# A change to a kernel

A Trainium2 kernel in raw Bass. Each change is traced through the code before it is run; then its result is given, and at the end why.

## The inputs

The reference program's inputs, by name, type and shape:

~~~text
L0_attn_q: float32 [8, 512, 256]
L0_attn_k: float32 [1, 1024, 256]
L0_attn_v: float32 [1, 1024, 256]
L0_attn_scale_factor: float32 [1]
L0_attn_dropout_p: float32 [1]
L0_ffn_Wfc_s: float32 [256, 1024]
L0_ffn_bfc_s: float32 [1024]
L0_ffn_Wproj_s: float32 [1024, 256]
L0_ffn_bproj_s: float32 [256]
L0_ffn_Wr: float32 [256, 8]
L0_ffn_Wfc: float32 [8, 256, 1024]
L0_ffn_bfc: float32 [8, 1024]
L0_ffn_Wproj: float32 [8, 1024, 256]
L0_ffn_bproj: float32 [8, 256]
~~~

## The kernel

This version passes the check below. Parts that the changes do not touch are left out, as marked.

~~~python
from contextlib import ExitStack, contextmanager
import concourse.bass as bass
from concourse import mybir
TOKENS, D = 4096, 256
BATCH, QLEN, KEYS = 8, 512, 1024
HID, EXPERTS, TOP = 1024, 8, 2
P = 128
TILE = 256
SUB = TILE // P
DC = D // P
HC = HID // P
BANKS = 4
SHARED = TOKENS // TILE
UNIT = 64
UNIT_SHIFT = 6
UNITS = (TOKENS * TOP + EXPERTS * (UNIT - 1)) // UNIT
HALVES, QUARTERS = EXPERTS, EXPERTS - 1
FULLS = (UNITS - 2 * HALVES - QUARTERS) // 4
SMALL = HALVES + QUARTERS
ROUTED = FULLS + SMALL
Q0, MIXED = 2 * HALVES, 2 * SMALL
KINDS = ((0, 0, FULLS, TILE), (1, FULLS, FULLS + HALVES, P), (2, FULLS + HALVES, ROUTED, UNIT))
CAP = TOKENS + P
SPARE = EXPERTS * CAP
QT = TOKENS // P
KC = KEYS // P
KH = KC // 2
WS = 256.0
EPS = 1e-5
ROW = 2 * D
ROWX = ROW + 4
QUADS = 4
QW = ROW // QUADS
NA = 8
R0 = NA
S3 = NA + ROUTED
GATHERS = 4
WARM = 31
X_LOADS = ((0, 1), (1, 1), (2, 2), (4, 4), (8, 4), (12, 4))
def size_of(j):
    if j % 2 == 0 or j >= MIXED:
        return TILE
    return P if j < Q0 else UNIT
def moe_attention_block(nc, q, k, v, wfc_s, bfc_s, wproj_s, bproj_s, wr, wfc, bfc, wproj, bproj, out):
    f32, f16 = mybir.dt.float32, mybir.dt.float16
    i32, u32 = mybir.dt.int32, mybir.dt.uint32
    ALU = mybir.AluOpType
    ACT = mybir.ActivationFunctionType
    AX = mybir.AxisListType.X
# ... lines 50 to 58 left out
    def dram(name, shape, dt):
        return nc.dram_tensor(name, shape, dt, kind="Internal").ap()
# ... lines 61 to 68 left out
    with ctx:
        def sb(name, shape, dt):
            return ctx.enter_context(nc.sbuf_tensor(name, shape, dt))
        def sem(name):
            return ctx.enter_context(nc.semaphore(name))
        def sem2(name):
            return [sem(name + "_even"), sem(name + "_odd")]
        def sb2(name, shape, dt):
            return [sb(name + str(n), shape, dt) for n in range(2)]
        ident_h = sb("ident_h", [P, P], f16)
        ident_f = sb("ident_f", [P, P], f32)
        before = sb("before", [P, P], f16)
# ... lines 81 to 89 left out
        acc = sb("acc", [P, QT, D], f32)
        x_t = sb("x_t", [P, SHARED, 2 * DC, TILE], f16)
        stats = sb("stats", [P, SUB, 6], f32)
        mean_var = sb2("mean_var", [P, SUB, 2], f32)
# ... lines 94 to 175 left out
        ps_h = ctx.enter_context(nc.psum_tensor("ps_h", [P, BANKS * 512], f32))
        ps_v = ctx.enter_context(nc.psum_tensor("ps_v", [P, 1024], f32))
        ps_t = ctx.enter_context(nc.psum_tensor("ps_t", [P, 1024], f32))
        ps_y = [ps_v[:, a * 512:a * 512 + D] for a in range(2)]
        tr16 = ps_t[:, 0:512].bitcast(f16)
        misc = ps_t[:, 512:1024]
        side = [ps_v[:, a * 512:(a + 1) * 512] for a in range(2)]
        side16 = [t.bitcast(f16) for t in side]
        def lg_ps(bank):
            return bank[:, 0:SUB * 2 * EXPERTS]
        def rk_ps(bank):
            return bank[:, 32:32 + SUB * EXPERTS]
        cn_ps = side[0][:, 48:48 + EXPERTS]
        bt_ps = misc[:, 128:128 + EXPERTS * HC + HC]
        s_const = sem("s_const")
        s_bias_in = sem("s_bias_in")
        s_wr_in = sem("s_wr_in")
        s_bpj_in = sem("s_bpj_in")
        s_x_in = [sem(f"s_x_in{n}") for n in range(len(X_LOADS))]
        s_row_out = sem2("s_row_out")
        s_wproj_in = sem("s_wproj_in")
        s_w_in = [sem(f"s_w_in{n}") for n in range(4)]
        s_w_out = [sem(f"s_w_out{n}") for n in range(4)]
        s_bt_out = sem("s_bt_out")
        s_scat = sem2("s_scat")
        s_y_out = sem("s_y_out")
        s_pad = sem("s_pad")
        s_xs_in = sem2("s_xs_in")
        s_wfc_in = sem2("s_wfc_in")
        s_bfc_in = sem2("s_bfc_in")
        s_wpj_in = sem2("s_wpj_in")
        s_bpjx_in = sem2("s_bpjx_in")
        s_kv_in = sem2("s_kv_in")
        s_sc_in = sem2("s_sc_in")
        s_gat = [sem(f"s_gat{n}") for n in range(GATHERS)]
        s_out = sem("s_out")
        s_iota = sem("s_iota")
        s_bt_tr = sem("s_bt_tr")
        s_bt = sem("s_bt")
        s_wr = sem("s_wr")
        s_w0_in = sem2("s_w0_in")
        s_w0_hi = sem2("s_w0_hi")
        s_w0_lo = sem2("s_w0_lo")
        s_w1_hi = sem("s_w1_hi")
        s_warm = sem("s_warm")
        s_lna = sem("s_lna")
        s_rstd = sem("s_rstd")
        s_xn = sem("s_xn")
        s_x0_hi = sem("s_x0_hi")
        s_x0_lo = sem("s_x0_lo")
        s_hl = sem("s_hl")
        s_bias = sem("s_bias")
        s_tr = sem("s_tr")
        s_xt = sem("s_xt")
        s_logit = sem("s_logit")
        s_ra = sem("s_ra")
        s_rank = sem("s_rank")
        s_rb = sem("s_rb")
        s_msum0 = sem("s_msum0")
        s_count = sem("s_count")
        s_table = sem("s_table")
        s_tail = sem2("s_tail")
        s_to = sem("s_to")
        s_row_tail = sem("s_row_tail")
        s_bias_e = sem("s_bias_e")
        s_wsc = sem("s_wsc")
        s_whi = sem("s_whi")
        s_wlo = sem("s_wlo")
        s_mm1 = sem("s_mm1")
        s_gelu = sem("s_gelu")
        s_hhi = sem("s_hhi")
        s_hlo = sem("s_hlo")
        s_mm2 = sem("s_mm2")
        s_ev = sem("s_ev")
        s_back = sem("s_back")
        s_kv_hi = sem("s_kv_hi")
        s_kv_lo = sem("s_kv_lo")
        s_k_out = sem2("s_k_out")
        s_k_in = sem2("s_k_in")
        s_k_t = sem("s_k_t")
        s_gexp = sem("s_gexp")
        s_gate = sem("s_gate")
        s_tr2 = sem("s_tr2")
        s_xt2 = sem("s_xt2")
        s_qk = sem("s_qk")
        s_mul = sem("s_mul")
        s_nm = sem("s_nm")
        s_exp = sem("s_exp")
        s_inv = sem("s_inv")
        s_pt = sem("s_pt")
        s_phi = sem("s_phi")
        s_plo = sem("s_plo")
        s_pv = sem("s_pv")
        s_gated = sem("s_gated")
        s_fin = sem("s_fin")
        LNA, RA, RB, TABLE = 5, 9, 6, 50
        CONSTS = 19
        COUNT_READ, PAD_ROWS = 5, 6
        def chain(eng, s, start):
            at = [start]
            def settle():
                wait_ge(eng, s, at[0])
            def link(ins, wait=False):
                ins.then_inc(s, 1)
                at[0] = at[0] + 1
                if wait:
                    settle()
            return link, settle
        def wait_ge(eng, s, value):
            eng.wait_ge(s, value)
            eng.nop(nofuse=True)
        @contextmanager
        def pairs(eng, first, end):
            with eng.Fori(0, (end - first) // 2) as m:
                yield eng.snap(m * 2 + first)
        def nth(n, par, each=16):
            return (n - par) * (each // 2) + each
        def rows(ap, first, n):
            return ap[ds(first, n), :].rearrange("(a p) d -> p a d", p=P)
        JOBS = 2 * EXPERTS
        SLOW = 10
        def scale_slot(n):
            return 2 * n if n < SLOW else 2 * SLOW + (n - SLOW) + (n - SLOW) // 3
        def hi_slot(n):
            return 2 * n + 1 if n < SLOW else scale_slot(n)
        def lo_slot(n, half):
            return 2 * n + 2 + half if n < SLOW else scale_slot(n) + 2
        LATE = list(range(NA * SUB, QT)) + list(range(NA * SUB))
        SUMS = (range(0, 5), range(5, 10), range(10, 15), range(15, 20), range(20, 24), range(24, 28), range(28, 32), ())
        def scattered(j, par, mixed):
            if mixed:
                return j * 24 + par * 8
            return j * 32 - 16 * SMALL
        def x_half(i, hl):
            return x_split[i % 3][:, :, 0:ROW].rearrange("p a (f h c) -> p h a f c", h=2, c=DC)[:, hl]
        def k_half(h, hl):
            return k_split[h].rearrange("p k (f h c) -> p h k f c", h=2, c=DC)[:, hl]
        def k_rowwise(h):
            return prob[h][:, :].rearrange("p (k c f) -> p k f c", k=KH, c=DC)
        def by_chunk(t):
            return t[:, :, :].rearrange("p a (c f) -> p a f c", c=DC)
        HH = HID // 2
        def half_cols(w, h, at=0):
            return w[:, at:at + DC * HID].rearrange("p (c n) -> p c n", c=DC)[:, :, h * HH:(h + 1) * HH]
        block = ctx.enter_context(nc.Block())
        @block.sync
        def _(sp):
            def load_x(n):
                first, count = X_LOADS[n]
                sp.dma_start(acc[:, first * SUB:(first + count) * SUB, :], rows(x_rows, first * TILE, count * TILE)
                             ).then_inc(s_x_in[n], 16)
# ... lines 327 to 344 left out
            def store_job(n):
                wait_ge(sp, s_wlo, 2 * (n + 2))
                if n < EXPERTS:
                    dst = wpack[n * P:(n + 1) * P, 0:4096]
                else:
                    dst = wpack[(n - EXPERTS) * P:(n - EXPERTS + 1) * P, 4096:8192]
                sp.dma_start(dst, splits[n % 4]).then_inc(s_w_out[n % 4], 16)
            def store_row(i):
                par = i % 2
                wait_ge(sp, s_xn, 2 * i + 2)
                sp.dma_start(key_scale[i:i + 1, :], xn[par][0:1, :, :].rearrange("p a d -> p (a d)")
                             ).then_inc(s_row_out[par], 16)
            def load_scale(b):
                for par in range(2):
                    wait_ge(sp, s_row_out[par], 16 * (b + 1))
                if b >= 2:
                    wait_ge(sp, s_mul, 4 * (b - 1))
                src = key_scale[2 * b:2 * b + 2, :].rearrange("r n -> (r n)")
                sp.dma_start(scale_b[b % 2][:, :], src.partition_broadcast(P)).then_inc(s_sc_in[b % 2], 16)
# ... lines 364 to 416 left out
            def expert_of(j):
                return sp.value_load(tab_e[0:1, ds(j, 1)], min_val=0, max_val=EXPERTS - 1)
# ... lines 419 to 429 left out
                def load():
                    sp.dma_start(w_fc[par][:, :], wpack[ds(e * P, P), 0:4096]).then_inc(s_wfc_in[par], 16)
                    if not first:
                        wait_ge(sp, s_gelu, BANKS * (R0 + j - 1))
                    sp.dma_start(b_fc[par][:, :], bfct_d[:, ds(e * HC, HC)]).then_inc(s_bfc_in[par], 16)
# ... lines 435 to 449 left out
                def load():
                    sp.dma_start(w_pj[par][:, :], wpack[ds(e * P, P), 4096:8192]).then_inc(s_wpj_in[par], 16)
                    if not first:
                        wait_ge(sp, s_ev, 2 * (R0 + j - 1))
                    sp.dma_start(b_pj[par][:, :], bias_e[ds(e, 1), :].rearrange("e n -> (e n)").partition_broadcast(P)
                                 ).then_inc(s_bpjx_in[par], 16)
# ... lines 456 to 464 left out
            def load_slots(j, par, n, first=False):
                if not first:
                    wait_ge(sp, s_xt2, j - 1)
                r = sp.value_load(tab_x[0:1, ds(j, 1)], min_val=0, max_val=SPARE)
                sp.reg_mov(row_at[par], r)
                for qd in range(QUADS if first else QUADS // 2):
                    src = slots_x[ds(r, n), qd * QW:(qd + 1) * QW].rearrange("(b t) f -> t b f", t=32)
                    sp.dma_start(x_quad[par][qd * 32:(qd + 1) * 32, 0:n // 32, :], src).then_inc(s_xs_in[par], 16)
            def load_tail(j, par, n, first=False):
                if not first:
                    wait_ge(sp, s_to, j - 1)
                r = sp.snap(row_was, min_val=0, max_val=SPARE)
                p = min(n, P)
                sp.dma_start(tail[par][0:p, 0:n // p, :].bitcast(f16),
                             slots_x[ds(r, n), ROW:].rearrange("(a p) d -> p a d", p=p)).then_inc(s_tail[par], 16)
# ... lines 480 to 519 left out
            def body2(j, par, slots=None, this=TILE):
                sp.reg_mov(row_was, row_at[par])
                if j is not LAST:
                    load_fc(j + 1, 1 - par)
                if slots is not None:
                    load_slots(j + 2, par, slots)
                load_pj(j, par, first=isinstance(j, int) and j == 1)
                load_tail(j, par, this, first=isinstance(j, int) and j == 1)
            LAST = ROUTED - 1
# ... lines 529 to 545 left out
            def load_y(p):
                u, n = LATE[p], p % GATHERS
                if p >= GATHERS:
                    wait_ge(sp, s_gated, 2 * (p - GATHERS) + 2)
                sp.dma_start(y_rows[:, n, :, :],
                             tokens_y[u * P * TOP:(u + 1) * P * TOP, :].rearrange("(p k) d -> p k d", k=TOP)
                             ).then_inc(s_gat[n], 16)
            def store_out(u):
                sp.dma_start(out_rows[u * P:(u + 1) * P, :], acc[:, u, :]).then_inc(s_out, 16)
# ... lines 555 to 602 left out
            def inv_std(i):
                par = i % 2
                wait_ge(pool, s_lna, (i + 1) * LNA)
                g.tensor_tensor(rstd[par][:, :], var_eps[par][:, :], neg_half[:, :], ALU.pow).then_inc(s_rstd, 1)
            def split_w_lo(m, piece):
                src, dst = stages[(m - 2) % 4], splits[(m - 2) % 4]
                if piece == 0:
                    wait_ge(pool, s_whi, m)
                at = piece * 1024
                g.tensor_tensor(dst[:, 2048 + at:3072 + at], src[:, at:at + 1024], dst[:, at:at + 1024],
                                ALU.subtract).then_inc(s_wlo, 1)
            def row_ends(i):
                wait_ge(pool, s_rb, (i + 1) * RB)
                for a in range(SUB):
                    end = x_split[i % 3][:, a, ROW:].bitcast(f32)
                    g.tensor_copy(end[:, 0:1], exp_all[:, (i * SUB + a) * TOP:(i * SUB + a) * TOP + 1]).then_inc(s_row_tail, 1)
                    g.tensor_copy(end[:, 1:2], token_2[:, i * SUB + a:i * SUB + a + 1]).then_inc(s_row_tail, 1)
                wait_ge(pool, s_row_tail, 2 * SUB * (i + 1))
            def send_rows(i, subs=range(SUB)):
                par = i % 2
                for a in subs:
                    for kk in range(TOP):
                        c = a * TOP + kk
                        g.indirect_dma_start(slots_x, bass.IndirectOffsetOnAxis(ap=pos_i[par][:, c:c + 1], axis=0),
                                             x_split[i % 3][:, a, :], None).then_inc(s_scat[par], 16)
            def scatter(i):
                row_ends(i)
                send_rows(i)
# ... lines 631 to 656 left out
            def scatter_y(j, par, n=TILE, mixed=False, first=False):
                wait_ge(pool, s_to, j + 1)
                wait_ge(pool, s_ev, 2 * (R0 + j) + 2)
                p = min(n, P)
                for a in range(n // p):
                    if not first or a:
                        wait_ge(pool, s_y_out, scattered(j, par, mixed) + 16 * a)
                    g.indirect_dma_start(tokens_y, bass.IndirectOffsetOnAxis(ap=to_i[par][0:p, a:a + 1], axis=0),
                                         y_sb[par][0:p, a, :], None).then_inc(s_y_out, 16)
# ... lines 666 to 678 left out
        def _(act):
            def scale_w(m):
                src = stages[(m - 2) % 4]
                act.wait_ge(s_w_in[(m - 2) % 4], 16 * ((m - 2) // 4 + 1))
                nc.scalar.mul(src, src, WS).then_inc(s_wsc, 1)
            def split_w_hi(m):
                n = m - 2
                src, dst = stages[n % 4], splits[n % 4]
                act.wait_ge(s_wsc, m - 1)
                if n in (2, 3):
                    act.wait_ge(s_mm2, 2 * NA)
                if n >= 4:
                    act.wait_ge(s_w_out[n % 4], 16 * (n // 4))
                nc.scalar.copy(dst[:, 0:2048], src).then_inc(s_whi, 1)
            def split_x_hi(i):
                par = i % 2
                if i >= 3:
                    act.wait_ge(s_scat[1 - par], 64 * ((i - 3) // 2 + 1))
                    act.wait_ge(s_tr, i - 2)
                act.wait_ge(s_xn, 2 * i + 2)
                nc.scalar.copy(x_half(i, 0), by_chunk(xn[par])).then_inc(s_hl, 1)
            def load_quads(j, par, n):
                act.wait_ge(s_xt2, j - 1)
                act.nop(nofuse=True)
                r = act.value_load(tab_x[0:1, ds(j, 1)], min_val=0, max_val=SPARE)
                for qd in range(QUADS // 2, QUADS):
                    src = slots_x[ds(r, n), qd * QW:(qd + 1) * QW].rearrange("(b t) f -> t b f", t=32)
                    act.dma_start(x_quad[par][qd * 32:(qd + 1) * 32, 0:n // 32, :], src).then_inc(s_xs_in[par], 16)
            def gelu(t, par, bias, first=False, n=TILE, banks=range(BANKS)):
                for b in banks:
                    act.wait_ge(s_mm1, BANKS * t + b + 1)
                    if not first:
                        act.wait_ge(s_hlo, BANKS * (t - 1) + b + 1)
                    for half in range(2):
                        hc = 2 * b + half
                        ins = nc.scalar.activation(h32[:, hc, 0:n], ps_h[:, hc * TILE:hc * TILE + n],
                                                   ACT.Gelu_apprx_tanh, bias=bias[:, hc:hc + 1], scale=1.0 / WS)
                    ins.then_inc(s_gelu, 1)
                    if b == 0 and not (isinstance(t, int) and t < 2):
                        act.wait_ge(s_mm2, 2 * (t - 1))
                    act.wait_ge(s_gelu, BANKS * t + b + 1)
                    nc.scalar.copy(h_split[par][:, 0, 2 * b:2 * b + 2, 0:n], h32[:, 2 * b:2 * b + 2, 0:n]).then_inc(s_hhi, 1)
            b_s = b_t[:, EXPERTS * HC:EXPERTS * HC + HC]
            act.wait_ge(s_const, CONSTS)
            nc.scalar.activation(gap_exp[:, 0:SUB], neg_half[:, :], ACT.Gelu_apprx_tanh).then_inc(s_warm, 1)
            for a in range(SUB):
                act.wait_ge(s_xn, a + 1)
                nc.scalar.copy(x_half(0, 0)[:, a], by_chunk(xn[0])[:, a]).then_inc(s_x0_hi, 1)
            for h in range(2):
                act.wait_ge(s_w0_in[h], 16)
                nc.scalar.mul(half_cols(w_shared[0], h), half_cols(w_stage[0], h), WS).then_inc(s_w0_hi[h], 1)
                if h == 0:
                    act.wait_ge(s_tr, 1)
                    nc.scalar.copy(x_t[:, 0, :, :], tr16[:, :].rearrange("p (c n) -> p c n", n=TILE)).then_inc(s_xt, 1)
            act.wait_ge(s_bt_tr, 1)
            nc.scalar.copy(b_t[:, :], bt_ps).then_inc(s_bt, 1)
            act.wait_ge(s_wr_in, 16)
            nc.scalar.mul(wr32[:, :, :], wr32[:, :, :], WS).then_inc(s_wr, 1)
            act.wait_ge(s_wr, 1)
            nc.scalar.copy(wr_s[:, :, 0:EXPERTS], wr32[:, :, :]).then_inc(s_wr, 1)
            act.wait_ge(s_bt, 1)
            gelu(0, 0, b_s, first=True, banks=(0,))
            split_x_hi(1)
            act.wait_ge(s_wproj_in, 16)
            nc.scalar.mul(w_shared[1][:, 0:1024], w_stage[1][:, 0:1024], WS).then_inc(s_w1_hi, 1)
            nc.scalar.mul(w_shared[1][:, 1024:2048], w_stage[1][:, 1024:2048], WS).then_inc(s_whi, 1)
            act.wait_ge(s_tr, 2)
            nc.scalar.copy(x_t[:, 1, :, :], tr16[:, :].rearrange("p (c n) -> p c n", n=TILE)).then_inc(s_xt, 1)
            gelu(0, 0, b_s, first=True, banks=(1, 2, 3))
            for i in range(1, NA):
                gelu(i, i % 2, b_s, banks=(0, 1))
                split_x_hi(i + 1)
                gelu(i, i % 2, b_s, banks=(2, 3))
                if i == 2:
                    act.wait_ge(s_kv_in[0], 32)
                    for h in range(2):
                        nc.scalar.copy(k_half(h, 0), k_rowwise(h)).then_inc(s_kv_hi, 1)
                if i == 4:
                    act.wait_ge(s_kv_in[1], 16)
                    nc.scalar.copy(v_split[:, 0, :, :], v_stage).then_inc(s_kv_hi, 1)
            def exp(u):
                par = u % 2
                act.wait_ge(s_nm, u + 1)
                if u >= 2:
                    act.wait_ge(s_inv, u - 1)
                nc.scalar.activation(prob[par][:, :], prob[par][:, :], ACT.Exp, bias=neg_max[par][:, 0:1],
                                     accum_out=row_sum[par][:, 0:1]).then_inc(s_exp, 1)
            def p_hi(u):
                par = u % 2
                for kk in range(2):
                    act.wait_ge(s_pt, 2 * u + kk + 1)
                    if kk == 0 and u >= 2:
                        act.wait_ge(s_pv, u - 1)
                    nc.scalar.copy(p_t[par][:, 0, 4 * kk:4 * kk + 4, :],
                                   ps_t[:, kk * 512:(kk + 1) * 512].rearrange("p (c n) -> p c n", n=P)).then_inc(s_phi, 1)
            def step2(j, par, n=TILE, following=None):
                if following is not None:
                    load_quads(j + 2, par, following)
                act.wait_ge(s_bfc_in[par], nth(j, par))
                gelu(R0 + j, par, b_fc[par], n=n)
# ... lines 779 to 822 left out
        def _(dve):
            ve = nc.vector
            def wait_x(i):
                for n, (first, count) in enumerate(X_LOADS):
                    if first == i:
                        dve.wait_ge(s_x_in[n], 16)
                        dve.nop(nofuse=True)
            def copy_xt(i, bank=tr16):
                dve.wait_ge(s_tr, i + 1)
                ve.tensor_copy(x_t[:, i, :, :], bank[:, :].rearrange("p (c n) -> p c n", n=TILE)).then_inc(s_xt, 1)
            def front_a(stat=None, route=None, bank=misc):
                if stat is not None:
                    i, par = stat, stat % 2
                    lna, lna_settle = chain(dve, s_lna, i * LNA)
                    wait_x(i)
                    lna(ve.bn_stats(stats[:, 0, :], acc[:, i * SUB, :]))
                if route is not None:
                    r, rpar = route, route % 2
                    ra, ra_settle = chain(dve, s_ra, r * RA)
                    dve.wait_ge(s_logit, r + 1)
                    ra(ve.tensor_reduce(logits[:, :, :], lg_ps(bank).rearrange("p (a h e) -> p a e h", a=SUB, h=2), AX, ALU.add))
                if stat is not None:
                    lna(ve.bn_stats(stats[:, 1, :], acc[:, i * SUB + 1, :]))
                if route is not None:
                    ra_settle()
                    for a in range(SUB):
                        ra(ve.max(top_v[:, a, :], logits[:, a, :]))
                    ra_settle()
                    for a in range(SUB):
                        ra(ve.max_index(top_i[:, a, :], top_v[:, a, :], logits[:, a, :]))
                if stat is not None:
                    lna_settle()
                    for a in range(SUB):
                        lna(ve.bn_aggr(mean_var[par][:, a, :], stats[:, a, :]))
                if route is not None:
                    ra_settle()
                    exp_r = exp_all[:, r * SUB * TOP:(r + 1) * SUB * TOP]
                    ra(ve.tensor_copy(exp_r.rearrange("p (a k) -> p a k", a=SUB), top_i[:, :, 0:TOP]))
                if stat is not None:
                    lna_settle()
                    lna(ve.tensor_scalar(var_eps[par][:, :], mean_var[par][:, :, 1], EPS, None, ALU.add))
                if route is not None:
                    ra_settle()
                    ra(ve.tensor_tensor(chosen[:, :, :, :].rearrange("p a k e -> p (a k) e"),
                                        exp_r.unsqueeze(2).to_broadcast([P, SUB * TOP, EXPERTS]),
                                        iota_e[:, :].unsqueeze(1).to_broadcast([P, SUB * TOP, EXPERTS]), ALU.is_equal))
                    ra(ve.tensor_tensor(gap_all[:, r * SUB:(r + 1) * SUB], top_v[:, :, 1], top_v[:, :, 0], ALU.subtract))
                    ra_settle()
                    ra(ve.tensor_tensor(mask[rpar][:, :, :], chosen[:, :, 0, :], chosen[:, :, 1, :], ALU.add))
            def normalize(i):
                par = i % 2
                dve.wait_ge(s_rstd, i + 1)
                if i >= 2:
                    dve.wait_ge(s_row_out[par], 16 * (i // 2))
                for a in range(SUB):
                    ve.tensor_scalar(xn[par][:, a, :], acc[:, i * SUB + a, :], mean_var[par][:, a, 0:1],
                                     rstd[par][:, a:a + 1], ALU.subtract, ALU.mult).then_inc(s_xn, 1)
            def split_x_lo(i):
                par = i % 2
                wait_ge(dve, s_hl, 2 * i - 1)
                ve.tensor_tensor(x_half(i, 1), by_chunk(xn[par]), x_half(i, 0), ALU.subtract).then_inc(s_hl, 1)
            def slots_first(r, bank=misc):
                rpar = r % 2
                rb, _ = chain(dve, s_rb, r * RB)
                dve.wait_ge(s_rank, r + 1)
                if r >= 2:
                    dve.wait_ge(s_scat[rpar], 64 * (r // 2))
                rb(ve.tensor_tensor(mask_sum[:, :], mask_sum[:, :], mask[rpar][:, 0, :], ALU.add))
                rb(ve.tensor_tensor(slot_of[:, :, :], rk_ps(bank).rearrange("p (a e) -> p a e", a=SUB),
                                    region[:, :].unsqueeze(1).to_broadcast([P, SUB, EXPERTS]), ALU.add))
            def slots_rest(r):
                rpar = r % 2
                rb, rb_settle = chain(dve, s_rb, r * RB + 2)
                rb_settle()
                pos_r = pos_all[:, r * SUB * TOP:(r + 1) * SUB * TOP]
                rb(ve.tensor_tensor(mask_sum[:, :], mask_sum[:, :], mask[rpar][:, 1, :], ALU.add))
                rb(ve.tensor_tensor(picked[:, :, :, :], chosen[:, :, :, :],
                                    slot_of[:, :, :].unsqueeze(2).to_broadcast([P, SUB, TOP, EXPERTS]), ALU.mult))
                rb_settle()
                rb(ve.tensor_reduce(pos_r, picked[:, :, :, :].rearrange("p a k e -> p (a k) e"), AX, ALU.add))
                rb_settle()
                rb(ve.tensor_copy(pos_i[rpar][:, :], pos_r))
            def front_b(norm=None, split=None, route=None, bank=misc):
                if norm is not None:
                    normalize(norm)
                if route is not None:
                    slots_first(route, bank)
                if split is not None:
                    split_x_lo(split)
                if route is not None:
                    slots_rest(route)
            def split_h(t, par, n=TILE, banks=range(BANKS)):
                for b in banks:
                    dve.wait_ge(s_hhi, BANKS * t + b + 1)
                    ve.tensor_tensor(h_split[par][:, 1, 2 * b:2 * b + 2, 0:n], h32[:, 2 * b:2 * b + 2, 0:n],
                                     h_split[par][:, 0, 2 * b:2 * b + 2, 0:n], ALU.subtract).then_inc(s_hlo, 1)
            def evict_shared(i, t, part=None):
                for a in range(SUB) if part is None else (part,):
                    u = i * SUB + a
                    dve.wait_ge(s_mm2, 2 * t + a + 1)
                    ve.scalar_tensor_tensor(out=acc[:, u, :], in0=ps_y[a][:, :], scalar=1.0 / WS,
                                            in1=acc[:, u, :], op0=ALU.mult, op1=ALU.add).then_inc(s_ev, 1)
            front_a(stat=0)
            normalize(0)
            for a in range(SUB):
                dve.wait_ge(s_x0_hi, a + 1)
                ve.tensor_tensor(x_half(0, 1)[:, a], by_chunk(xn[0])[:, a], x_half(0, 0)[:, a], ALU.subtract
                                 ).then_inc(s_x0_lo, 1)
            def split_w0_lo(h):
                dve.wait_ge(s_w0_hi[h], 1)
                ve.scalar_tensor_tensor(out=half_cols(w_shared[0], h, 2048), in0=half_cols(w_stage[0], h), scalar=WS,
                                        in1=half_cols(w_shared[0], h), op0=ALU.mult, op1=ALU.subtract
                                        ).then_inc(s_w0_lo[h], 1)
            def split_w1_lo(piece):
                dve.wait_ge(s_whi if piece else s_w1_hi, 1)
                at = piece * 1024
                ve.scalar_tensor_tensor(out=w_shared[1][:, 2048 + at:3072 + at], in0=w_stage[1][:, at:at + 1024], scalar=WS,
                                        in1=w_shared[1][:, at:at + 1024], op0=ALU.mult, op1=ALU.subtract
                                        ).then_inc(s_wlo, 1)
            split_w0_lo(0)
            front_a(stat=1)
            split_w0_lo(1)
            ve.memset(mask_sum[:, :], 0.0).then_inc(s_msum0, 1)
            normalize(1)
            dve.wait_ge(s_const, CONSTS)
            dve.wait_ge(s_msum0, 1)
            split_h(0, 0, banks=(0,))
            split_x_lo(1)
            front_a(route=0)
            split_w1_lo(0)
            front_b(route=0)
            split_h(0, 0, banks=(1,))
            front_a(stat=2)
            split_h(0, 0, banks=(2, 3))
            def split_key_lo(h):
                dve.wait_ge(s_kv_hi, 1 + h)
                ve.tensor_tensor(k_half(h, 1), k_rowwise(h), k_half(h, 0), ALU.subtract).then_inc(s_kv_lo, 1)
            def split_value_lo():
                dve.wait_ge(s_kv_hi, 3)
                ve.tensor_tensor(v_split[:, 1, :, :], v_stage, v_split[:, 0, :, :], ALU.subtract).then_inc(s_kv_lo, 1)
            def turn_keys(m):
                h, at = m // 2, 8 * (m % 2)
                dve.wait_ge(s_k_in[h], 16 * QUADS)
                ve.transpose(k_t[:, :, m * TILE:(m + 1) * TILE].rearrange("p c (b t) -> p b c t", t=32),
                             k_quad[h][:, at:at + 8, :].rearrange("p b (r c) -> p b c r", r=32)).then_inc(s_k_t, 1)
            front_a(route=1)
            normalize(2)
            split_h(1, 1, banks=(0,))
            split_x_lo(2)
            split_w1_lo(1)
            slots_first(1)
            copy_xt(2)
            split_h(1, 1, banks=(1, 2))
            evict_shared(0, 0, part=0)
            split_h(1, 1, banks=(3,))
            slots_rest(1)
            evict_shared(0, 0, part=1)
            for i in range(2, NA):
                front_a(stat=i + 1, route=i)
                split_h(i, i % 2, banks=(0,))
                front_b(norm=i + 1)
                split_h(i, i % 2, banks=(1,))
                front_b(split=i + 1)
                split_h(i, i % 2, banks=(2,))
# ... lines 987 to 1011 left out
            def p_lo(u):
                par = u % 2
                dve.wait_ge(s_exp, u + 1)
                if u >= 2:
                    dve.wait_ge(s_fin, u - 1)
                ve.reciprocal(inv_sum[par][:, :], row_sum[par][:, :]).then_inc(s_inv, 1)
                for kk in range(2):
                    dve.wait_ge(s_phi, 2 * u + kk + 1)
                    ve.tensor_tensor(p_t[par][:, 1, 4 * kk:4 * kk + 4, :],
                                     ps_t[:, kk * 512:(kk + 1) * 512].rearrange("p (c n) -> p c n", n=P),
                                     p_t[par][:, 0, 4 * kk:4 * kk + 4, :], ALU.subtract).then_inc(s_plo, 1)
            def finish(u):
                par = u % 2
                dve.wait_ge(s_inv, u + 1)
                dve.wait_ge(s_pv, u + 1)
                ve.scalar_tensor_tensor(out=acc[:, u, :], in0=ps_y[par][:, :], scalar=inv_sum[par][:, 0:1],
                                        in1=acc[:, u, :], op0=ALU.mult, op1=ALU.add).then_inc(s_fin, 1)
# ... lines 1029 to 1037 left out
            def in_order(tab, src, top):
                turns = tab[:, 0:MIXED].rearrange("o (n k) -> o k n", k=2)
                link(ve.tensor_scalar(turns[:, 0, :], src[:, 0:SMALL], float(top), None, ALU.min))
                link(ve.tensor_scalar(turns[:, 1, :], src[:, FULLS:], float(top), None, ALU.min))
                link(ve.tensor_scalar(tab[:, MIXED:], src[:, SMALL:FULLS], float(top), None, ALU.min))
# ... lines 1043 to 1113 left out
            def turn_slots(j, par, n=TILE):
                dve.wait_ge(s_xs_in[par], nth(j, par, 16 * QUADS))
                if not (isinstance(j, int) and j < 2):
                    dve.wait_ge(s_mm1, BANKS * (R0 + j - 1))
                ve.transpose(x_t[:, par, :, 0:n].rearrange("p c (b t) -> p b c t", t=32),
                             x_quad[par][:, 0:n // 32, :].rearrange("p b (r c) -> p b c r", r=32)).then_inc(s_xt2, 1)
            for u in range(QT):
# ... lines 1121 to 1149 left out
            def evict(t, par, bias, subs=SUB, first=False):
                for a in range(subs):
                    dve.wait_ge(s_mm2, 2 * t + a + 3 - subs)
                    ve.scalar_tensor_tensor(out=y_sb[par][:, a, :], in0=ps_y[a][:, :], scalar=1.0 / WS,
                                            in1=bias[:, 0:D], op0=ALU.mult, op1=ALU.add).then_inc(s_ev, SUB // subs)
            def rows_of(j, par, n=TILE, mixed=False):
                p = min(n, P)
                dve.wait_ge(s_bpjx_in[par], nth(j, par))
                dve.wait_ge(s_tail[par], nth(j, par))
                if not (isinstance(j, int) and j < 2):
                    dve.wait_ge(s_y_out, scattered(j - 1, 1 - par, mixed))
                ve.scalar_tensor_tensor(out=to_i[par][0:p, 0:n // p], in0=tail[par][0:p, 0:n // p, 0],
                                        scalar=b_pj[par][0:p, D:D + 1], in1=tail[par][0:p, 0:n // p, 1],
                                        op0=ALU.not_equal, op1=ALU.add).then_inc(s_to, 1)
            def evict_turned(j):
                dve.wait_ge(s_mm2, 2 * (R0 + j) + 2)
                ve.tensor_scalar(y_turned, ps_y[0][:, 0:DC * UNIT], 1.0 / WS, None, ALU.mult).then_inc(s_ev, 1)
            def evict2(j, par, n=TILE):
                if n == UNIT:
                    dve.wait_ge(s_back, j - Q0 + 1)
                    ve.tensor_tensor(y_sb[par][0:UNIT, 0, :], ps_y[1][0:UNIT, :], b_pj[par][0:UNIT, 0:D], ALU.add
                                     ).then_inc(s_ev, 1)
                else:
                    evict(R0 + j, par, b_pj[par], SUB if n == TILE else 1, first=isinstance(j, int) and j < 2)
            def body2(j, par, prev=TILE, this=TILE, following=TILE, mixed=True):
                first = 2 if following == UNIT else 3
                split_h(R0 + j, par, this, banks=range(first))
                turn_slots(j + 1, 1 - par, n=following)
                split_h(R0 + j, par, this, banks=range(first, 3))
                if prev == UNIT:
                    evict_turned(j - 1)
                split_h(R0 + j, par, this, banks=(3,))
                rows_of(j - 1, 1 - par, prev, mixed)
                evict2(j - 1, 1 - par, prev)
# ... lines 1184 to 1202 left out
            rows_of(ROUTED - 2, 1)
            rows_of(ROUTED - 1, 0)
            evict2(ROUTED - 2, 1)
            def add_routed(p):
                u, n = LATE[p], p % GATHERS
                dve.wait_ge(s_gat[n], 16 * (p // GATHERS + 1))
                if p == 0:
                    dve.wait_ge(s_gate, 3)
                for kk in range(TOP):
                    if kk:
                        dve.wait_ge(s_gated, 2 * p + 1)
                    ve.scalar_tensor_tensor(out=acc[:, u, :], in0=y_rows[:, n, kk, :], scalar=gates[:, u, kk:kk + 1],
                                            in1=acc[:, u, :], op0=ALU.mult, op1=ALU.add).then_inc(s_gated, 1)
            for i in range(NA, SHARED):
                t = S3 + i - NA
                split_h(t, t % 2)
                if i == NA:
                    evict2(ROUTED - 1, 0)
                else:
                    if i > NA + 1:
                        dve.wait_ge(s_gated, TOP * SUMS[i - NA - 1][0])
                    evict_shared(i - 1, t - 1)
                    dve.wait_ge(s_ev, 2 * t)
                    for p in SUMS[i - NA - 1]:
                        add_routed(p)
            dve.wait_ge(s_gated, 2 * QT)
            evict_shared(SHARED - 1, S3 + SHARED - 1 - NA)
        @block.tensor
        def _(pe):
            mm = nc.tensor.matmul
            TERMS = ((0, 0), (0, 1), (1, 0))
            def transpose_quads(src, out=tr16, subs=range(SUB)):
                for hl in range(2):
                    for c in range(DC):
                        for a in subs:
                            n = (hl * DC + c) * TILE + a * P
                            chunk = src[:, a, 0:ROW].rearrange("p (f k) -> p k f", k=2 * DC)
                            ins = nc.tensor.transpose(out[:, n:n + P],
                                                      chunk[:, hl * DC + c, :], ident_h[:, :])
                return ins
            def tr1(i):
                pe.wait_ge(s_hl, 2 * i)
                if i:
                    pe.wait_ge(s_xt, i)
                transpose_quads(x_split[i % 3]).then_inc(s_tr, 1)
            def tr1_side(i, u):
                pe.wait_ge(s_hl, 2 * i)
                pe.wait_ge(s_fin, u - 1)
                transpose_quads(x_split[i % 3], out=side16[u % 2]).then_inc(s_tr, 1)
            def router(i, bank=misc):
                pe.wait_ge(s_xt, i + 1)
                if 0 < i < NA:
                    pe.wait_ge(s_rb, RB * (i - 1) + 2)
                for a in range(SUB):
                    for n in range(2 * DC):
                        ins = mm(lg_ps(bank)[:, a * 16:(a + 1) * 16], x_t[:, i, n, a * P:(a + 1) * P], wr_s[:, n % DC, :],
                                 start=n == 0, stop=n == 2 * DC - 1)
                ins.then_inc(s_logit, 1)
            def rank(i, bank=misc):
                par = i % 2
                pe.wait_ge(s_ra, (i + 1) * RA)
                if i:
                    pe.wait_ge(s_rb, (i - 1) * RB + 3)
                for a in range(SUB):
                    o = rk_ps(bank)[:, a * EXPERTS:(a + 1) * EXPERTS]
                    mm(o, before[:, :], mask[par][:, a, :], start=True, stop=False)
                    if a == 1:
                        mm(o, ones_h[:, :], mask[par][:, 0, :], start=False, stop=False)
                    ins = mm(o, ones_h[:, :], mask_sum[:, :], start=False, stop=True)
                ins.then_inc(s_rank, 1)
            def count_all(i):
                pe.wait_ge(s_ra, (i + 1) * RA)
                pe.wait_ge(s_rb, (i - 1) * RB + 3)
                mm(cn_ps, ones_h[:, :], mask_sum[:, :], start=True, stop=False)
                for a in range(SUB):
                    ins = mm(cn_ps, ones_h[:, :], mask[i % 2][:, a, :], start=False, stop=a == SUB - 1)
                ins.then_inc(s_count, 1)
            def up_banks(t, x, w, banks, cols=TILE):
                wv = w[:, :].rearrange("p (h c n) -> p h c n", h=2, c=DC)
                for b in banks:
                    if isinstance(t, int) and t == R0:
                        pe.wait_ge(s_mul, QT - 1 + b // 2)
                    elif not (isinstance(t, int) and t == 0):
                        pe.wait_ge(s_gelu, BANKS * (t - 1) + b + 1)
                    for hc in (2 * b, 2 * b + 1):
                        n = 0
                        for wl, xl in TERMS:
                            for c in range(DC):
                                ins = mm(ps_h[:, hc * TILE:hc * TILE + cols], wv[:, wl, c, hc * P:(hc + 1) * P],
                                         x[:, xl * DC + c, 0:cols], start=n == 0, stop=n == 3 * DC - 1)
                                n += 1
                    ins.then_inc(s_mm1, 1)
            def up_shared(i, t, banks=range(BANKS)):
                pe.wait_ge(s_xt, i + 1)
                up_banks(t, x_t[:, i, :, :], w_shared[0], banks)
            def down(t, par, w, subs=range(SUB), each=1):
                pe.wait_ge(s_hlo, BANKS * (t + 1))
                wv = w[:, :].rearrange("p (h c n) -> p h c n", h=2, c=HC)
                for a in subs:
                    if isinstance(t, int) and t == R0:
                        pe.wait_ge(s_fin, QT - 1 + a)
                    elif not (isinstance(t, int) and t == 0):
                        pe.wait_ge(s_ev, 2 * (t - 1) + a + 1)
                    n = 0
                    for wl, xl in TERMS:
                        for c in range(HC):
                            ins = mm(ps_y[a][:, :], h_split[par][:, xl, c, a * P:(a + 1) * P], wv[:, wl, c, :],
                                     start=n == 0, stop=n == 3 * HC - 1)
                            n += 1
                    ins.then_inc(s_mm2, each)
            pe.wait_ge(s_const, CONSTS)
            for n in range(WARM):
                mm(ps_v[:, 0:P], ident_h[:, :], ident_h[:, :], start=True, stop=True)
            for a in range(SUB):
                pe.wait_ge(s_x0_lo, a + 1)
                ins = transpose_quads(x_split[0], subs=(a,))
            ins.then_inc(s_tr, 1)
            pe.wait_ge(s_bias_in, 32)
            nb = EXPERTS * HC + HC
            nc.tensor.transpose(bt_ps, b_rows[:, :], ident_f[0:nb, 0:nb]).then_inc(s_bt_tr, 1)
            def keep_busy(count):
                for n in range(count):
                    mm(ps_v[:, 0:P], ident_h[:, :], ident_h[:, :], start=True, stop=True)
            def up_first():
                wv = w_shared[0][:, :].rearrange("p (h c n) -> p h c n", h=2, c=DC)
                pe.wait_ge(s_xt, 1)
                pe.wait_ge(s_w0_hi[0], 1)
                for hc in range(2):
                    n = 0
                    for wl, xl in TERMS:
                        if wl and hc == 0:
                            pe.wait_ge(s_w0_lo[0], 1)
                        for c in range(DC):
                            ins = mm(ps_h[:, hc * TILE:(hc + 1) * TILE], wv[:, wl, c, hc * P:(hc + 1) * P],
                                     x_t[:, 0, xl * DC + c, :], start=n == 0, stop=n == 3 * DC - 1)
                            n += 1
                ins.then_inc(s_mm1, 1)
            up_first()
            up_shared(0, 0, (1,))
            pe.wait_ge(s_w0_lo[1], 1)
            up_shared(0, 0, (2,))
            pe.wait_ge(s_wr, 3)
            pe.wait_ge(s_bt, 1)
            router(0)
            up_shared(0, 0, (3,))
            tr1(1)
            keep_busy(9)
            rank(0)
            keep_busy(6)
            up_shared(1, 1, (0,))
            router(1)
            def down_first(a, terms):
                wv = w_shared[1][:, :].rearrange("p (h c n) -> p h c n", h=2, c=HC)
                pe.wait_ge(s_hlo, BANKS)
                for n in terms:
                    wl, xl = TERMS[n]
                    for c in range(HC):
                        ins = mm(ps_y[a][:, :], h_split[0][:, xl, c, a * P:(a + 1) * P], wv[:, wl, c, :],
                                 start=n == 0 and c == 0, stop=n == 2 and c == HC - 1)
                return ins
            up_shared(1, 1, (1, 2, 3))
            pe.wait_ge(s_whi, 1)
            down_first(0, (0, 1))
            rank(1)
            down_first(1, (0, 1))
            tr1(2)
            pe.wait_ge(s_wlo, 2)
            for a in range(SUB):
                down_first(a, (2,)).then_inc(s_mm2, 1)
            router(2)
            for i in range(2, NA):
                up_shared(i, i)
                down(i - 1, 1 - i % 2, w_shared[1], (0,))
                rank(i)
                tr1(i + 1)
                down(i - 1, 1 - i % 2, w_shared[1], (1,))
                if i + 1 < NA:
                    router(i + 1)
            def scores(u):
                par, i = u % 2, u // SUB
                pe.wait_ge(s_xt, i + 1)
                if u >= 2:
                    pe.wait_ge(s_mul, u - 1)
                else:
                    pe.wait_ge(s_k_t, KC // 2)
                    pe.wait_ge(s_gelu, BANKS * (NA - 1) + 2 * par + 2)
                for half in range(2):
                    n = 0
                    for kl, ql in TERMS:
                        for c in range(DC):
                            lo = par * KEYS + half * 512
                            ins = mm(ps_h[:, lo:lo + 512], x_t[:, i, ql * DC + c, par * P:(par + 1) * P],
                                     k_t[:, kl * DC + c, half * 512:(half + 1) * 512], start=n == 0, stop=n == 3 * DC - 1)
                            n += 1
                ins.then_inc(s_qk, 1)
            def transpose_probs(u):
                pe.wait_ge(s_exp, u + 1)
                if u == 0:
                    pe.wait_ge(s_xt, NA + 1)
                    pe.wait_ge(s_rb, (NA - 1) * RB + 2)
                for kk in range(2):
                    if u:
                        pe.wait_ge(s_plo, 2 * (u - 1) + kk + 1)
                    for c in range(4 * kk, 4 * kk + 4):
                        ins = nc.tensor.transpose(ps_t[:, c * P:(c + 1) * P], prob[u % 2][:, c * P:(c + 1) * P], ident_f[:, :])
                    ins.then_inc(s_pt, 1)
            def side_read(u):
                k, phase = u // 3, u % 3
                i = NA + 1 + k
                if phase == 0 and i - 1 < SHARED:
                    pe.wait_ge(s_ra, (i - 1) * RA + 1)
                if phase == 1 and i - 1 < SHARED:
                    pe.wait_ge(s_rb, (i - 1) * RB + 2)
                if phase == 2 and i < SHARED:
                    pe.wait_ge(s_xt, i + 1)
                if u == 22:
                    pe.wait_ge(s_table, COUNT_READ)
# ... lines 1420 to 1453 left out
            def up2(j, par, n=TILE, banks=range(BANKS)):
                pe.wait_ge(s_xt2, j + 1)
                pe.wait_ge(s_wfc_in[par], nth(j, par))
                up_banks(R0 + j, x_t[:, par, :, :], w_fc[par], banks, cols=n)
            def down_turned(j, par):
                pe.wait_ge(s_hlo, BANKS * (R0 + j + 1))
                pe.wait_ge(s_ev, 2 * (R0 + j - 1) + 1)
                wv = w_pj[par].rearrange("p (h c n) -> p h c n", h=2, c=HC)
                for f in range(DC):
                    n = 0
                    for wl, xl in TERMS:
                        for c in range(HC):
                            ins = mm(ps_y[0][:, f * UNIT:(f + 1) * UNIT], wv[:, wl, c, f * P:(f + 1) * P],
                                     h_split[par][:, xl, c, 0:UNIT], start=n == 0, stop=n == 3 * HC - 1)
                            n += 1
                ins.then_inc(s_mm2, SUB)
            def turn_back(j):
                wait_ge(pe, s_ev, 2 * (R0 + j) + 1)
                for f in range(DC):
                    ins = nc.tensor.transpose(ps_y[1][0:UNIT, f * P:(f + 1) * P], y_turned[:, f * UNIT:(f + 1) * UNIT],
                                              ident_f[:, :])
                ins.then_inc(s_back, 2)
            def down2(j, par, n=TILE):
                pe.wait_ge(s_wpj_in[par], nth(j, par))
                if n == UNIT:
                    down_turned(j, par)
                elif n == TILE:
                    down(R0 + j, par, w_pj[par])
                else:
                    down(R0 + j, par, w_pj[par], subs=(0,), each=SUB)
# ... lines 1484 to 1496 left out
            def body2(j, par, prev=TILE, this=TILE, back=False):
                up2(j, par, this)
                if back:
                    turn_back(j - 2)
                down2(j - 1, 1 - par, prev)
# ... lines 1502 to 1515 left out
            for i in range(NA, SHARED):
                t = S3 + i - NA
                up_shared(i, t)
                if i == NA:
                    down2(ROUTED - 1, 0)
# ... lines 1521 to 1523 left out
_INS = ["L0_attn_q", "L0_attn_k", "L0_attn_v", "L0_ffn_Wfc_s", "L0_ffn_bfc_s", "L0_ffn_Wproj_s", "L0_ffn_bproj_s",
        "L0_ffn_Wr", "L0_ffn_Wfc", "L0_ffn_bfc", "L0_ffn_Wproj", "L0_ffn_bproj"]
_OUTS = [((8, 512, 256), "float32")]
def kernel(**inputs):
# ... lines 1528 to 1533 left out
    for name in _INS:
        a = _np.ascontiguousarray(inputs[name])
        arrays[f"in_{name}_dram"] = a
        args.append(nc.dram_tensor(f"in_{name}_dram", a.shape, _mybir.dt.from_np(a.dtype), kind="ExternalInput").ap())
    for n, (shape, dtype) in enumerate(_OUTS):
        dt = _mybir.dt.from_np(_np.dtype(dtype))
        args.append(nc.dram_tensor(f"out_{n}_dram", shape, dt, kind="ExternalOutput").ap())
# ... lines 1541 to 1544 left out
~~~

## The check

Each version is built for the chip and then run in the instruction-level simulator with its race detector on. The run must end, and the outputs must be finite and agree with the reference within bounds. A version can fail by a data race, a semaphore race, a deadlock, NaN or inf, wrong values, a read of memory that it has not written, or a refusal by the build. The simulator fills memory that was never written with NaN and refuses most reads of bytes that still belong to an earlier tile.

## Change 1, to the kernel above

~~~diff
--- before.py
+++ after.py
@@ -227,6 +227,7 @@
         s_bias = sem("s_bias")
         s_tr = sem("s_tr")
         s_xt = sem("s_xt")
+        s_xt_lo = sem("s_xt_lo")
         s_logit = sem("s_logit")
         s_ra = sem("s_ra")
         s_rank = sem("s_rank")
@@ -729,7 +730,8 @@
                 nc.scalar.mul(half_cols(w_shared[0], h), half_cols(w_stage[0], h), WS).then_inc(s_w0_hi[h], 1)
                 if h == 0:
                     act.wait_ge(s_tr, 1)
-                    nc.scalar.copy(x_t[:, 0, :, :], tr16[:, :].rearrange("p (c n) -> p c n", n=TILE)).then_inc(s_xt, 1)
+                    nc.scalar.copy(x_t[:, 0, 0:DC, :], tr16[:, 0:DC * TILE].rearrange("p (c n) -> p c n", n=TILE)
+                                   ).then_inc(s_xt, 1)
             act.wait_ge(s_bt_tr, 1)
             nc.scalar.copy(b_t[:, :], bt_ps).then_inc(s_bt, 1)
             act.wait_ge(s_wr_in, 16)
@@ -939,6 +941,8 @@
                 ve.scalar_tensor_tensor(out=w_shared[1][:, 2048 + at:3072 + at], in0=w_stage[1][:, at:at + 1024], scalar=WS,
                                         in1=w_shared[1][:, at:at + 1024], op0=ALU.mult, op1=ALU.subtract
                                         ).then_inc(s_wlo, 1)
+            dve.wait_ge(s_tr, 1)
+            ve.tensor_copy(x_t[:, 0, DC:, :], tr16[:, DC * TILE:].rearrange("p (c n) -> p c n", n=TILE)).then_inc(s_xt_lo, 1)
             split_w0_lo(0)
             front_a(stat=1)
             split_w0_lo(1)
@@ -1244,6 +1248,8 @@
                 pe.wait_ge(s_hl, 2 * i)
                 if i:
                     pe.wait_ge(s_xt, i)
+                if i == 1:
+                    pe.wait_ge(s_xt_lo, 1)
                 transpose_quads(x_split[i % 3]).then_inc(s_tr, 1)
             def tr1_side(i, u):
                 pe.wait_ge(s_hl, 2 * i)
@@ -1330,6 +1336,8 @@
                 for hc in range(2):
                     n = 0
                     for wl, xl in TERMS:
+                        if xl and hc == 0:
+                            pe.wait_ge(s_xt_lo, 1)
                         if wl and hc == 0:
                             pe.wait_ge(s_w0_lo[0], 1)
                         for c in range(DC):
@@ -1346,10 +1354,10 @@
             router(0)
             up_shared(0, 0, (3,))
             tr1(1)
-            keep_busy(9)
+            keep_busy(18)
+            up_shared(1, 1, (0,))
             rank(0)
-            keep_busy(6)
-            up_shared(1, 1, (0,))
+            up_shared(1, 1, (1,))
             router(1)
             def down_first(a, terms):
                 wv = w_shared[1][:, :].rearrange("p (h c n) -> p h c n", h=2, c=HC)
@@ -1360,7 +1368,7 @@
                         ins = mm(ps_y[a][:, :], h_split[0][:, xl, c, a * P:(a + 1) * P], wv[:, wl, c, :],
                                  start=n == 0 and c == 0, stop=n == 2 and c == HC - 1)
                 return ins
-            up_shared(1, 1, (1, 2, 3))
+            up_shared(1, 1, (2, 3))
             pe.wait_ge(s_whi, 1)
             down_first(0, (0, 1))
             rank(1)
~~~

### Trace

1. Hunks in order.
- A new semaphore `s_xt_lo`.
- ACT: the first copy shrinks to `x_t[:, 0, 0:DC, :]` from `tr16[:, 0:DC * TILE]`, still incrementing `s_xt`.
- DVE, before `split_w0_lo(0)`: a wait on `s_tr` >= 1, then a copy of `tr16[:, DC * TILE:]` into `x_t[:, 0, DC:, :]`, incrementing `s_xt_lo`.
- PE `tr1`: for i == 1, a wait on `s_xt_lo` >= 1.
- PE `up_first`: a wait on `s_xt_lo` before the xl = 1 term of hc 0.
- PE order: `keep_busy(18)`, `up_shared(1, 1, (0,))`, `rank(0)`, `up_shared(1, 1, (1,))`, `router(1)`; the later call keeps banks 2 and 3.

2. Semaphore count. The printed semaphores come to about 110, and the new one adds one. The skill gives 256 per NeuronCore. There is room.

3. Shapes. DC = 2 and TILE = 256, so DC * TILE = 512. `tr16` is 512 fp32 viewed as f16, 1024 elements wide. ACT takes 0..511 and DVE 512..1023; each becomes [P, 2, 256]. The destinations are chunks 0, 1 and 2, 3 of `x_t[:, 0]`. Both engines may read f16 from PSUM, and the DVE start is byte 1024 of the bank, so it is element aligned. Together the two copies cover all that the old single copy wrote.

4. Do the readers of the low half wait? In `up_first`, TERMS is (0,0), (0,1), (1,0). The first term reads chunks 0 and 1 after `s_xt` >= 1. The second has xl = 1 and first meets `pe.wait_ge(s_xt_lo, 1)`. For hc = 1 that wait has already passed on the same queue. `up_shared(0, 0, ...)`, `router(0)` and later `scores(0)` come after it in PE order. No reader can meet unwritten low chunks.

5. Is the overwrite of `tr16` held? `tr1(1)` waits `s_xt` >= 1, which is ACT's half, and `s_xt_lo` >= 1, which is DVE's half. Later, `tr1(2)` waits `s_xt` >= 2, and PE order carries the earlier wait forward. The write-after-read hazard is covered for both halves.

6. Can the new DVE wait block for ever? `s_tr` = 1 comes from PE after `s_const` >= 19, the warm matmuls and `s_x0_lo` >= 1 and 2. DVE has already issued both `s_x0_lo` increments. The constants cannot depend on later DVE work in a new way: before `s_x0_lo`, DVE waits `s_x0_hi`, and ACT reaches that only after `act.wait_ge(s_const, CONSTS)`. The wait therefore ends.

7. Can the PE reorder deadlock? `up_shared(1, 1, (0,))` needs `s_xt` >= 2 and `s_gelu` >= 1. ACT order is gelu bank 0 of t = 0, `split_x_hi(1)`, two multiplications, a wait for `s_tr` >= 2, the copy giving `s_xt` = 2, then gelu banks 1 to 3. `s_tr` = 2 comes from `tr1(1)`, which needs `s_hl` >= 2. That comes from DVE's `split_x_lo(1)`, ahead of `front_a(route=0)`. None of this needs `rank(0)`.

DVE then waits `s_rank` >= 1 in `slots_first(0)`, and `rank(0)` needs only `s_ra` >= 9. Next, `up_shared(1, 1, (1,))` needs `s_gelu` >= 2. ACT's `gelu(0, ..., first=True, banks=(1, 2, 3))` has no `s_hlo` wait, and `s_mm1` reached 4 before `tr1(1)`. `router(1)` needs `s_rb` >= 2, which `slots_first(0)` supplies. Banks 2 and 3 need `s_gelu` >= 3 and 4, also from ACT alone. No cycle appears.

8. Do the `s_mm1` counts still name the right banks? For t = 1 the banks are issued 0, 1, 2, 3, giving 5, 6, 7, 8. `gelu(1, ...)` waits `BANKS * t + b + 1`, the same values. Each `ps_h` bank is rewritten only after its own `s_gelu` value, so bank 1 waits for 2.

9. PSUM use in the moved span. `keep_busy` writes `ps_v[:, 0:P]`, bank 0 of `ps_v`; the first `evict_shared` read comes much later, after `s_mm2`. `rank(0)` writes `misc` after the route read signalled `s_ra`, and `router(1)` writes it only after `slots_first(0)` finished. The move leaves both protections in place.

10. Now the two copies against each other. Which banks do they read? `tr16 = ps_t[:, 0:512].bitcast(f16)`: 512 fp32 are 2048 bytes, one whole bank. ACT's half is bytes 0..1023 and DVE's is bytes 1024..2047 of that same bank, on all 128 partitions. The bytes are disjoint, but the bank and all four quadrants are shared.

11. Does anything order them? ACT waits `s_tr` >= 1 and copies. DVE waits `s_tr` >= 1 and copies. ACT does not wait on `s_xt_lo`, and DVE does not wait on `s_xt` before its copy. DVE's following wait, `s_w0_hi[0]` in `split_w0_lo(0)`, stands after the copy, and that increment precedes ACT's copy anyway. Nothing separates them. When the weight multiplication finishes before the transposes, both start on the same increment and each streams 512 elements.

12. Is a pair of reads harmless? The Trainium skill's PSUM page says no: two engines on one bank and quadrant collide with reads against reads included, disjoint columns too, raising `PSUM_COLLISION`, and colliding readers mostly get wrong data. Same-bank access by two engines has to be ordered by bank × quadrant, not by address.

13. How does the rest of the code treat banks? `router(0)` waits on `s_bt`, although `bt_ps` occupies columns 128 onward and the logits columns 0 to 31 of `misc`; that orders a PE write and an ACT read in different columns of one bank. In `p_hi` and `p_lo`, DVE reads bank kk only after `s_phi` for that kk, while ACT goes on to the other bank. The printed lines show no second unordered ACT and DVE pair on one bank. The new pair stands alone.

14. Weighing. Data coverage, semaphore counts, the overwrite and the reordered PE stream all close. The one fault found is the unordered ACT and DVE read of the `tr16` bank. By the chip's rule it is a bank conflict, classed with data races. Two things could still let the version through: a detector that ignores two reads, or a schedule in which the weight multiplication delays ACT past DVE's copy. The forecast is a PSUM bank conflict at the first split copy, with real doubt on whether two reads are reported.

Verdict before the run: it fails with a data race (chance of passing: 42 in 100).

### Result

The version failed with a data race.

~~~text
PsumBankConflict: PSUM bank conflict (core 0): Activation READ(ps_t) and the earlier DVE READ(ps_t) both use PSUM bank 6, partitions 0-31, and nothing orders them: the earlier instruction is DVE instruction #10 and engine Activation is only synchronized with DVE instructions through #9.
Prior Instruction I-4678 : DVE TensorCopy wait:S[s_tr]>=1 out=[dt.float16@x_t_set+512:[[16384, 128], [1, 512]]] in=[dt.float16@ps_t_set+512:[[2048, 128], [1, 512]]]  update:S[s_xt_lo]++1
Current Instruction I-3043 : ACT TensorCopy wait:S[s_tr]>=1 out=[dt.float16@x_t_set:[[16384, 128], [1, 512]]] in=[dt.float16@ps_t_set:[[2048, 128], [1, 512]]]  update:S[s_xt]++1
~~~

## Trying a fix

Steps 10 to 12 found this: I-4678, DVE instruction #10, and I-3043 on ACT both read PSUM bank 6 after `s_tr` >= 1; ACT is ordered only through #9. Waiting on `s_xt` before DVE's copy orders them, and `up_first` still starts on ACT's half.

~~~diff
--- before.py
+++ after.py
@@ -943,4 +943,5 @@
                                         ).then_inc(s_wlo, 1)
             dve.wait_ge(s_tr, 1)
+            dve.wait_ge(s_xt, 1)
             ve.tensor_copy(x_t[:, 0, DC:, :], tr16[:, DC * TILE:].rearrange("p (c n) -> p c n", n=TILE)).then_inc(s_xt_lo, 1)
             split_w0_lo(0)
~~~

ACT's copy must finish before DVE reads the bank, and `tr1(1)` still waits for both. The second `s_xt` increment follows `tr1(1)`, hence `s_xt_lo`, so it cannot race with the new wait. ACT's copy needs only the weight load and transposes that DVE has already fed, so no cycle appears. The remaining risk is a fault in the reordered PE stream that this conflict hid. Chance of passing: 88 in 100.

The patched version passed the check.

The pass confirms that the added wait closes the conflict and that the reordered PE stream survives with it; the patched version was not run on a chip. The patch cures the fault by ordering the two reads. It gives up their overlap: DVE starts its half after ACT's copy. An `act.wait_ge(s_xt_lo, 1)` before ACT's copy would also order them, but would put the half that `up_first` needs first behind DVE's.

## Why change 1 failed

The rule, in the message and on the Trainium skill's PSUM page, goes by bank and quadrant, reads against reads included; disjoint columns do not help. Before the change one ACT copy read the whole bank, and `tr1(1)` waited for it through `s_xt`.

On a chip, overlapping reads raise `PSUM_COLLISION` and mostly return wrong data, by that page. Whether these two overlap in time is not run.

The trace in hindsight. The forecast was right, and steps 10 to 12 decided it.

The result settles both doubts in step 14. The checker does report two reads, and it objects to missing order ("nothing orders them"), so a schedule that delays ACT would not excuse the pair. The patched version keeps both the split copy and the PE reorder that step 7 cleared. Step 13's last sentence, that the new pair stands alone, reaches past the printed lines; the patched version's pass bears it out under the check.

To carry over. When one engine's copy out of PSUM is split between ACT and DVE, check whether both parts lie in one bank and share a quadrant; if so, waits must order the two reads, even though their bytes are disjoint. The same goes for any two accesses by different engines, reads or writes, to one bank and quadrant.
